# A change to a kernel

A Trainium2 kernel in raw Bass. Each change is traced through the code before it is run; then its result is given, and at the end why.

## The inputs

From the reference program:

~~~python
kernel_name = 'mk_seq_preln_d1_jaxref_r4_c3c013'
~~~

The reference program's inputs, by name, type and shape:

~~~text
L0_attn_x: float32 [4, 2048, 512]
L0_attn_time_maa_k: float32 [1, 1, 512]
L0_attn_time_maa_v: float32 [1, 1, 512]
L0_attn_time_maa_r: float32 [1, 1, 512]
L0_attn_time_maa_g: float32 [1, 1, 512]
L0_attn_time_decay: float32 [32, 1]
L0_attn_time_faaaa: float32 [32, 1]
L0_attn_Wr: float32 [512, 512]
L0_attn_Wk: float32 [512, 512]
L0_attn_Wv: float32 [512, 512]
L0_attn_Wg: float32 [512, 512]
L0_attn_Wo: float32 [512, 512]
L0_attn_gamma: float32 [512]
L0_attn_beta: float32 [512]
L0_ffn_W0: float32 [2048, 512]
L0_ffn_bias0: float32 [2048]
L0_ffn_W1: float32 [512, 2048]
L0_ffn_bias1: float32 [512]
~~~

## The kernel

This version passes the check below. Parts that the changes do not touch are left out, as marked.

~~~python
from contextlib import ExitStack
import numpy as np
import concourse.bass as bass
from concourse import mybir
F32, F16, I32, U16 = mybir.dt.float32, mybir.dt.float16, mybir.dt.int32, mybir.dt.uint16
ALU = mybir.AluOpType
ACT = mybir.ActivationFunctionType
AX = mybir.AxisListType
P = 128
C = 512
H, N = 32, 16
G = C // P
HID = 2048
Q = 64
BT, NT = 256, 2
# ... lines 16 to 18 left out
UNITS = 16
RING = 5
LN_EPS = 1e-5
GN_EPS = 1e-5 * 144
KS = 2.0 ** 10
# ... lines 24 to 31 left out
def rsqrt_step(eng, k, done, at, x, y, t):
# ... lines 33 to 36 left out
    elif k == 1:
        op = eng.tensor_scalar(y.bitcast(I32), t.bitcast(I32), -1.0, float(RSQRT_MAGIC), ALU.mult, ALU.add)
    elif k % 3 == 2:
        op = eng.tensor_tensor(t, y, y, ALU.mult)
    elif k % 3 == 0:
# ... lines 42 to 46 left out
STACK_PER = 16 * 3
STEADY = 3
BY_DMA = STEADY + 1
# ... lines 50 to 57 stand in the diff
    return PIECES * n + PREPARED_AT[n].index(place) if n < 2 and place in PREPARED_AT[n] else None
def rows(t):
    return slice(P * t, P * t + P)
def by_head(ap):
    return ap.rearrange("p (h d) -> p h d", h=H)
def program(nc, ctx, a, consts, x, out, wd, nb):
    def sb(name, shape, dt=F32, own=ctx):
        return own.enter_context(nc.sbuf_tensor(name, shape, dt))
    def ps(name, shape, dt=F32):
        return ctx.enter_context(nc.psum_tensor(name, shape, dt))
    def sem(name):
        return ctx.enter_context(nc.semaphore(name))
# ... lines 70 to 75 left out
    ident = sb("ident", [P, P])
    WT = sb("WT", [P, 5, 2, G, C], F16)
    rho = sb("rho", [P, 5])
    f_rho = sb("f_rho", [P, PIECES + 1])
    f_scl = sb("f_scl", [P, PIECES + 1])
# ... lines 81 to 108 left out
    mix = sb("mix", [P, 2, 2, G, BT], F16)
    B = ps("B", [P, C])
    YT = ps("YT", [P, 3, C])
    Y = YT[:, 0:2, :]
    T32 = YT[:, 2, :]
    F = ps("F", [P, 2, C])
# ... lines 115 to 123 stand in the diff
    s_w = [sem(f"s_w{t}") for t in range(RING)]
    s_e0, s_n, s_x, s_t = (sem(f"s_{v}") for v in ("e0", "n", "x", "t"))
    s_bn, s_va, s_rs, s_mean, s_xn, s_X, s_xT, s_carry, s_dx, s_mix, s_mh, s_ml = (
        sem(f"s_{v}") for v in ("bn", "va", "rs", "mean", "xn", "X", "xT", "carry", "dx", "mix", "mh", "ml"))
    s_xw, s_xwT = sem("s_xw"), sem("s_xwT")
    s_yw, s_ywT = sem("s_yw"), sem("s_ywT")
    s_pK, s_pR, s_pG, s_pV, s_kh, s_kl, s_rh, s_rl = (
        sem(f"s_{v}") for v in ("pK", "pR", "pG", "pV", "kh", "kl", "rh", "rl"))
    s_vh, s_vl, s_vw, s_vwh, s_vwl, s_kN, s_tg, s_gT = (
        sem(f"s_{v}") for v in ("vh", "vl", "vw", "vwh", "vwl", "kN", "tg", "gT"))
    s_sc, s_am, s_ah, s_al, s_av, s_in, s_kv, s_km, s_S, s_wsf, s_Sh, s_Sl, s_yi, s_y = (
        sem(f"s_{v}") for v in ("sc", "am", "ah", "al", "av", "in", "kv", "km", "S", "wsf", "Sh", "Sl", "yi", "y"))
    s_ylo = sem("s_ylo")
    s_sq, s_gs, s_gn, s_yn, s_yT, s_af, s_yg, s_ygh, s_ygl, s_Wo, s_x1, s_zero = (
        sem(f"s_{v}") for v in ("sq", "gs", "gn", "yn", "yT", "af", "yg", "ygh", "ygl", "Wo", "x1", "zero"))
    s_fbn, s_xh, s_fx, s_up, s_h, s_dn, s_e, s_o = (
        sem(f"s_{v}") for v in ("fbn", "xh", "fx", "up", "h", "dn", "e", "o"))
# ... lines 141 to 161 left out
        at = of_rows(first, last)
# ... lines 163 to 172 left out
        at = slice(EDGES[first], EDGES[last + 1])
# ... lines 174 to 179 left out
        at = slice(EDGES[kind], EDGES[kind + 1])
# ... lines 181 to 183 left out
        at = of_rows(*has(n))
        eng.wait_ge(s_rs, powers(n) + RSQRT_STEPS)
        eng.scalar_tensor_tensor(out=rs_n[:, at, :], in0=mv[:, at, :, 0], scalar=-1.0,
                                 in1=rs_r[:, :].rearrange("p (k c) -> p k c", k=2)[:, at, 0:NT],
                                 op0=ALU.mult, op1=ALU.mult).then_inc(s_mean, 1)
# ... lines 189 to 203 left out
    def act_norm(eng, n):
        eng.wait_ge(s_mean, n + 1)
        for t in range(NT):
            eng.activation(xa[:, t, :], xa[:, t, :], ACT.Identity, bias=rs_n[:, 0, t:t + 1],
                           scale=rs_r[:, t:t + 1]).then_inc(s_xn, 1)
    def act_xT(eng, n):
# ... lines 210 to 213 left out
        for t in range(NT):
            eng.wait_ge(s_X, NT * n + t + 1)
            src = T32 if t else B[:, :]
            eng.activation(xnT[:, :, 1 + P * t:1 + P * t + P], src.rearrange("p (g t) -> p g t", g=G),
                           ACT.Copy).then_inc(s_xT, 1)
    def halves(fp32):
        return fp32.bitcast(U16).rearrange("p a (b h) -> p a b h", h=2)
    def act_x_words(eng, n):
        eng.wait_ge(s_xn, NT * (n + 1))
        eng.wait_ge(s_al, 8 * (n - 1))
        for h in range(2):
            eng.activation(x_words[:, h * NT * C:(h + 1) * NT * C].rearrange("p (t c) -> p t c", t=NT),
                           halves(xa[:, :, :])[:, :, :, h], ACT.Copy).then_inc(s_xw, 1)
# ... lines 227 to 230 left out
    def act_x_join(eng, n):
# ... lines 232 to 235 left out
        src = x_wordsT.rearrange("p (h t g k) -> p h g t k", h=2, t=NT, g=G)
        dst = halves(xnT[:, :, 1:BT + 1]).rearrange("p g (t k) h -> p h g t k", t=NT)
        for h in range(2):
            eng.activation(dst[:, h], src[:, h], ACT.Copy).then_inc(s_xT, 1)
    def act_mix_hi(eng, n, m):
        eng.wait_ge(s_mix, 4 * n + m + 1)
        if m >= 2:
            eng.wait_ge((s_pK, s_pR)[m - 2], 2 * n + 2)
        elif due(2 * n):
            eng.wait_ge((s_pV, s_pG)[m], 2 * n)
        eng.activation(mix[:, m % 2, 0, :, :], mixf[:, m % 2, :, :], ACT.Copy).then_inc(s_mh, 1)
    def mix_lo(eng, n, m):
        eng.wait_ge(s_mh, 4 * n + m + 1)
        eng.tensor_tensor(mix[:, m % 2, 1, :, :], mixf[:, m % 2, :, :], mix[:, m % 2, 0, :, :],
                          ALU.subtract).then_inc(s_ml, 1)
    def pe_X(eng, n, t):
        eng.wait_ge(s_xn, NT * n + t + 1)
        dst = T32 if t else B
        for g in range(G):
            tr = eng.transpose(dst[:, rows(g)], xa[:, t, rows(g)], ident[:, :])
        tr.then_inc(s_X, 1)
    def place_of(j):
        if j < RING:
            return ring[:, j, :, :].rearrange("p k e -> p (k e)")
        if j < RING + 2:
            return hT[:, 8 * (j - RING):8 * (j - RING) + 8, :].rearrange("p k t -> p (k t)")
        return x1[:, 1, :, :].rearrange("p t c -> p (t c)").bitcast(F16)
# ... lines 263 to 280 stand in the diff
    def dve_power(eng, k, done, at, most, root, scale):
        if k > 0:
            eng.wait_ge(done, at + k)
        if k == 0:
            op = eng.tensor_scalar(root, most, 1e-24, None, ALU.max)
        elif k == 1:
            op = eng.tensor_scalar(root.bitcast(I32), root.bitcast(I32), 1, None, ALU.logical_shift_right)
        elif k == 2:
            op = eng.tensor_scalar(root.bitcast(I32), root.bitcast(I32), 1.0, float(SQRT_BIAS), ALU.mult, ALU.add)
        elif k == 3:
            op = eng.tensor_scalar(root.bitcast(I32), root.bitcast(I32), EXP_BITS, None, ALU.bitwise_and)
        elif k == 4:
            op = eng.reciprocal(scale, root)
        elif k == 5:
            op = eng.tensor_scalar(scale, scale, KS, None, ALU.mult)
# ... lines 296 to 299 left out
    s_wlo = sem("s_wlo")
    def dve_weight_lo(eng, u, half, src):
        at = 2 * ORDER.index(u) + half
        eng.wait_ge(s_wlo, at)
        two = slice(2 * half, 2 * half + 2)
        eng.scalar_tensor_tensor(out=WT[:, u, 1, two, :], in0=src, scalar=scl[:, u:u + 1],
                                 in1=WT[:, u, 0, two, :], op0=ALU.mult, op1=ALU.subtract).then_inc(s_wlo, 1)
    def prepare():
# ... lines 308 to 314 left out
        dist, after, same = (tabs[:, Q * k:Q * k + Q] for k in range(3))
# ... lines 316 to 323 left out
        diag = sb("diag", [P, NT * 8, Q], F32, own)
        tp = (F[:, :, :], own.enter_context(nc.psum_tensor("tp1", [P, 2, C], F32))[:, :, :], Y)
        landed = [own.enter_context(nc.semaphore(f"landed{u}")) for u in range(5)]
        s_tab, s_means, s_sum, s_all, s_tr, s_hi = (
            own.enter_context(nc.semaphore(f"s_{v}")) for v in ("tab", "means", "sum", "all", "tr", "hi"))
# ... lines 329 to 333 left out
        def load(eng, u):
            if u in (K_, R_):
                source = weights[u].rearrange("(b q e) c -> b e q c", b=G, q=4)
# ... lines 337 to 359 left out
        def act_hi(eng, u):
            eng.wait_ge(s_scl[u], POW2_PER - 1)
            for half in range(2):
                at = 2 * ORDER.index(u) + half
                eng.wait_ge(s_tr, at + 1)
                eng.activation(WT[:, u, 0, 2 * half:2 * half + 2, :], tp[at % 3], ACT.Identity,
                               scale=scl[:, u:u + 1]).then_inc(s_hi, 1)
# ... lines 367 to 566 left out
    vw32 = sb("vw32", [P, C])
    vw = sb("vw", [P, NT, 2, C], F16)
    gT = sb("gT", [P, 3, 2, BT])
    att32 = sb("att32", [P, 2, C])
    att = sb("att", [P, 2, 2, 2 * C], F16)
    kv = sb("kv", [P, C])
    S = sb("S", [P, C])
    Shl = sb("Shl", [P, 2, 2, C], F16)
# ... lines 575 to 578 left out
    ygT = sb("ygT", [P, G, BT])
    yg = sb("yg", [P, 2, G, BT], F16)
    f_bn = sb("f_bn", [P, NT, 6])
# ... lines 582 to 587 stand in the diff
    y_words = ygT[:, :, :].rearrange("p g t -> p (g t)").bitcast(U16)
    y_wordsT = y[:, :, :].rearrange("p t c -> p (t c)").bitcast(U16)
    def gate_at(n, half):
        return (2 * n + half) % 3
    def y_by_dma(n):
# ... lines 593 to 607 stand in the diff
    def dve_piece_most(eng):
        eng.wait_ge(s_psq, 2 * PIECES)
        eng.tensor_reduce(f_most[:, :], f_sum[:, PIECES:2 * PIECES], AX.X, ALU.max).then_inc(s_pm, 1)
    def dve_piece_scale(eng, k):
        eng.wait_ge(s_pall, k + 1)
        at = slice(PIECES, PIECES + 1) if k else slice(0, PIECES)
# ... lines 614 to 664 stand in the diff
            for i, (a, b) in enumerate(PASSES):
                for kk in range(G):
                    mm = eng.matmul(out[:, gg * BT:(gg + 1) * BT], WT[:, w, a, kk, rows(g)],
                                    mix[:, m % 2, b, kk, :], start=(i == 0 and kk == 0), stop=(i == 2 and kk == G - 1))
        return mm
# ... lines 670 to 672 left out
    def pe_K(eng, n, half):
        if due(n):
            eng.wait_ge(s_am, 8 * (n - 1) + 7 + half)
        pe_project_T(eng, sc[:, half, :], K_, n, 0, half).then_inc(s_pK, 1)
# ... lines 677 to 684 left out
            pe_project_T(eng, T32, R_, n, 1, 1).then_inc(s_pR, 1)
    def pe_V(eng, n, t):
        if due(NT * n):
# ... lines 688 to 693 stand in the diff
                                start=(i == 0 and kk == 0), stop=(i == 2 and kk == G - 1))
        mm.then_inc(s_pV, 1)
    def pe_yT(eng, n):
        p = n - 1
        if n < nb:
# ... lines 699 to 706 stand in the diff
                tr = eng.transpose(sc[:, t, rows(g)], y[:, t, rows(g)], ident[:, :])
            tr.then_inc(s_yT, 1)
    def pe_scores(eng, n, c):
# ... lines 710 to 717 stand in the diff
            if c:
                eng.wait_ge(s_am, 8 * n + 2 * (c - 1) + x + 1)
            for gg in range(2):
                g = 2 * x + gg
                for q in range(4):
                    for p in range(2):
                        head = slice(Q * p, Q * p + Q)
                        mm = eng.matmul(sc[Q * p:Q * p + Q, x, gg * BT + Q * q:gg * BT + Q * q + Q],
                                        kx[head, q, g, Q * c:Q * c + Q], rx[head, q, g, Q * c:Q * c + Q],
                                        start=True, stop=True)
            mm.then_inc(s_sc, 1)
    def pe_att_v(eng, n, t):
# ... lines 730 to 736 left out
        for q in range(16):
            at = 4 * N * (q % 8)
            for a in range(2):
                for cc in range(2):
                    pair = YT[Q * cc:Q * cc + Q, 2 * (q // 8), at:at + 4 * N]
                    if a == 0:
                        mm = eng.matmul(pair, att[:, cc, 0, Q * q:Q * q + Q], vbd[:, t, cc, :, :, N * q:N * q + N],
                                        start=True, stop=False)
                    else:
                        mm = eng.matmul(pair[:, 0:2 * N], att[:, cc, 1, Q * q:Q * q + Q],
                                        vbd[:, t, cc, 0, :, N * q:N * q + N], start=False, stop=True)
                    if q == 15 and a == 1:
                        mm.then_inc(s_av, 1)
    def pe_from_state(eng, n, t):
# ... lines 751 to 755 left out
        for g in range(G):
            for i, (a, b) in enumerate(PASSES):
                for cc in range(2):
                    at = P * t + Q * cc
                    mm = eng.matmul(Y[Q * cc:Q * cc + Q, 1, rows(g)], rT[:, a, g, at:at + Q],
                                    Shl[:, cc, b, rows(g)], start=(i == 0), stop=(i == 2))
                    if g == G - 1 and i == 2:
                        mm.then_inc(s_in, 1)
    def pe_kv(eng, n, t, ahead):
# ... lines 765 to 776 left out
        for g in range(G):
            for i, (a, b) in enumerate(PASSES):
                for cc in range(2):
                    part = slice(Q * cc, Q * cc + Q)
                    dst = Y[:, 1, rows(g)] if cc else T32[:, rows(g)]
                    mm = eng.matmul(dst, kN[part, a, g, t, :], vw[part, t, b, rows(g)],
# ... lines 783 to 794 left out
    def pe_Wo(eng, n, t):
# ... lines 796 to 804 left out
        for i, (a, b) in enumerate(PASSES):
            for kk in range(G):
                mm = eng.matmul(B[:, :], yg[:, a, kk, rows(t)], WT[:, O_, b, kk, :],
# ... lines 808 to 811 left out
    def pe_up(eng, n, j):
        f = n - 2
        use = UNITS * f + j
# ... lines 815 to 827 left out
        for i in range(2):
            for a in range(2):
                for kk in range(G):
                    mm = eng.matmul(up_place(f, j)[:, i * BT:(i + 1) * BT],
# ... lines 832 to 837 left out
    def pe_last_down(eng):
        f = nb - 1
        eng.wait_ge(s_h, NH * nb)
        for t, at, width, count in LAST_PARTS:
            for j in range(4, 8):
# ... lines 843 to 845 left out
                for i in range(2):
                    k = 2 * j + i
                    for a in range(2):
                        mm = eng.matmul(last_place(t, at, width), hT[:, k, rows(t)],
# ... lines 850 to 852 left out
    def pe_down_of_last(eng, j):
        f = nb - 1
        use = UNITS * f + 8 + j
        eng.wait_ge(s_w[use % RING], 16 * (use // RING + 1))
        eng.wait_ge(s_h, NH * f + 2 * j + 2)
        for i in range(2):
            k = 2 * j + i
            for t, at, width, _ in LAST_PARTS:
# ... lines 861 to 864 left out
                for a in range(2):
                    mm = eng.matmul(last_place(t, at, width), hT[:, k, rows(t)],
# ... lines 867 to 869 left out
    def pe_down(eng, f, j):
# ... lines 871 to 873 left out
        use = UNITS * f + 8 + j
        eng.wait_ge(s_w[use % RING], 16 * (use // RING + 1))
        if f == nb - 2:
            eng.wait_ge(s_h, NH * f + 2 * j + 2)
        for i in range(2):
            k = 2 * j + i
            for t in range(NT):
# ... lines 881 to 884 left out
                for a in range(2):
                    mm = eng.matmul(F[:, t, :], hT[:, k, rows(t)], ring[:, use % RING, i, a * C:(a + 1) * C],
                                    start=(k == 0 and a == 0), stop=(k == NH - 1 and a == 1))
        mm.then_inc(s_dn, 1)
# ... lines 889 to 906 left out
    def pe_step(eng, n):
        att_n, tail, ff, ahead, late = in_step(n)
# ... lines 909 to 925 left out
            pe_R(eng, n, 0)
        if late:
# ... lines 928 to 946 stand in the diff
            pe_V(eng, n, 1)
            pe_prepare(eng, n, "V1")
        if ff:
            pe_up(eng, n, 1)
        if tail and not y_by_dma(n - 1):
# ... lines 952 to 963 stand in the diff
        if ff:
            pe_up(eng, n, 4)
        if att_n:
            pe_scores(eng, n, 1)
            pe_prepare(eng, n, "sc1")
        if ff:
            pe_up(eng, n, 5)
        if att_n:
            pe_G(eng, n, 1, n < STEADY)
            pe_prepare(eng, n, "G1")
        if ff:
            pe_up(eng, n, 6)
        if att_n:
# ... lines 977 to 979 left out
            pe_prepare(eng, n, "sc2")
        if ff:
# ... lines 982 to 987 stand in the diff
            pe_down(eng, n - 2, 0)
        if att_n:
            pe_scores(eng, n, 3)
            pe_prepare(eng, n, "sc3")
        if ff:
# ... lines 993 to 995 left out
        if ff:
# ... lines 997 to 1000 left out
        if ff:
# ... lines 1002 to 1004 left out
        return eng.scalar_tensor_tensor(out=dst[:, 1, g2, :], in0=projected.rearrange("p (g t) -> p g t", g=2),
                                        scalar=1.0 / KS, in1=dst[:, 0, g2, :], op0=ALU.mult, op1=ALU.subtract)
    def dve_K_lo(eng, n, half):
        eng.wait_ge(s_kh, 2 * n + half + 1)
        dve_lo(eng, sc[:, half, :], kT, half).then_inc(s_kl, 1)
    def dve_R_lo(eng, n, half):
        eng.wait_ge(s_rh, 2 * n + half + 1)
        dve_lo(eng, T32 if half else B[:, :], rT, half).then_inc(s_rl, 1)
    def dve_variance(eng, n, t):
        eng.wait_ge(s_sq, NT * n + t + 1)
        eng.tensor_reduce(gn_s[:, t, :], by_head(ysq[:, :]), AX.X, ALU.add).then_inc(s_gs, 1)
# ... lines 1016 to 1022 left out
        at = NT + H * t
        eng.tensor_tensor(by_head(y[:, t, :]), by_head(y[:, t, :]),
                          rs_r[:, at:at + H].unsqueeze(2).to_broadcast([P, H, N]), ALU.mult).then_inc(s_yn, 1)
    def dve_gated(eng, n):
        eng.wait_ge(s_af, G * (n + 1))
        for half in range(2):
            g2 = slice(2 * half, 2 * half + 2)
            eng.tensor_tensor(ygT[:, g2, :], ygT[:, g2, :], gT[:, gate_at(n, half), :, :], ALU.mult).then_inc(s_yg, 1)
# ... lines 1031 to 1033 left out
        eng.scalar_tensor_tensor(out=x1[:, n % 2, t, :], in0=B[:, :], scalar=out_scale[:, 0:1],
                                 in1=x1[:, n % 2, t, :], op0=ALU.mult, op1=ALU.add).then_inc(s_x1, 1)
    def dve_carry(eng, n):
        eng.wait_ge(s_mix, 4 * n)
        eng.tensor_scalar(xnT[:, :, 0:1], xnT[:, :, BT:BT + 1], flag[:, n:n + 1], None, ALU.mult).then_inc(s_carry, 1)
    def dve_vw(eng, n, t):
# ... lines 1040 to 1045 stand in the diff
        eng.wait_ge(s_vh, NT * n + t + 1)
        for p in range(2):
            last = eng.scalar_tensor_tensor(
                out=vN[:, t, 1, p, :].rearrange("p (q d) -> p q d", d=N),
                in0=Y[:, t, :].rearrange("p (q a d) -> p a q d", a=2, d=N)[:, p], scalar=1.0 / KS,
                in1=vN[:, t, 0, p, :].rearrange("p (q d) -> p q d", d=N), op0=ALU.mult, op1=ALU.subtract)
        last.then_inc(s_vl, 1)
    def dve_weigh(eng, n, c):
        for x in range(2):
# ... lines 1055 to 1057 left out
            eng.tensor_tensor(att32[:, x, :], sc[:, x, :], wmask[:, 8 * x:8 * x + 8, :].rearrange("p q i -> p (q i)"),
                              ALU.mult).then_inc(s_am, 1)
    def dve_weights_lo(eng, n, c):
        for x in range(2):
            eng.wait_ge(s_ah, 8 * n + 2 * c + x + 1)
            eng.tensor_tensor(att[:, c % 2, 1, C * x:C * x + C], att32[:, x, :], att[:, c % 2, 0, C * x:C * x + C],
                              ALU.subtract).then_inc(s_al, 1)
    def dve_state(eng, n, c):
        eng.wait_ge(s_kv, NCH * n + c + 1)
        dst = kv[:, :].rearrange("p (g c) -> p g c", g=G)
        src = (Y[:, 1, :] if c % 2 else T32).rearrange("p (g c) -> p g c", g=G)
        mask = headmask[:, :].unsqueeze(1).to_broadcast([P, G, P])
        if c < NCH - 1:
            eng.tensor_tensor(dst, src, mask, ALU.mult).then_inc(s_km, 1)
# ... lines 1072 to 1089 left out
        at = gate_at(n, half)
        eng.scalar_tensor_tensor(out=gT[:, at, :, :], in0=gT[:, at, :, :], scalar=1.0,
                                 in1=B[:, :].rearrange("p (g t) -> p g t", g=2),
                                 op0=ALU.add, op1=ALU.mult).then_inc(s_gT, 1)
# ... lines 1094 to 1126 left out
        for i, (t, at, width, count) in enumerate(LAST_PARTS):
# ... lines 1128 to 1218 left out
    def dve_step(eng, n):
        att_n, tail, ff, ahead, late = in_step(n)
# ... lines 1221 to 1234 left out
        if n <= nb + 1:
# ... lines 1236 to 1260 left out
            for k in range(RSQRT_STEPS):
                dve_power_half(eng, n, k)
                if att_n:
                    if k == 1 and not early:
                        dve_K_lo(eng, n, 0)
                    elif k == 6:
                        dve_K_lo(eng, n, 1)
                    elif k == 8 and not early:
# ... lines 1269 to 1272 left out
            if tail:
                for t in range(NT):
                    dve_normalized(eng, n - 1, t)
# ... lines 1276 to 1302 stand in the diff
            dve_dx(eng, n + 1)
            for m in range(2):
# ... lines 1305 to 1331 stand in the diff
        if att_n:
# ... lines 1333 to 1339 stand in the diff
            dve_residual(eng, n - 1, 1)
            dve_f_stats(eng, n - 1)
    def act_project_hi(eng, projected, at, dst, half, src, made):
        eng.wait_ge(projected, at)
        eng.activation(dst[:, 0, 2 * half:2 * half + 2, :], src.rearrange("p (g t) -> p g t", g=2), ACT.Copy,
                       scale=1.0 / KS).then_inc(made, 1)
    def act_K_hi(eng, n, half):
        if due(n) and half == 0:
            eng.wait_ge(s_kx, STACK_PER * n)
            eng.wait_ge(s_kN, 16 * n)
        act_project_hi(eng, s_pK, 2 * n + half + 1, kT, half, sc[:, half, :], s_kh)
    def act_R_hi(eng, n, half):
        if due(n) and half == 0:
            eng.wait_ge(s_rx, STACK_PER * n)
            eng.wait_ge(s_in, NCH * n)
        act_project_hi(eng, s_pR, 2 * n + half + 1, rT, half, T32 if half else B[:, :], s_rh)
    def act_V_hi(eng, n, t):
# ... lines 1357 to 1359 left out
        eng.activation(vN[:, t, 0, :, :].rearrange("p a (q d) -> p a q d", d=N),
                       Y[:, t, :].rearrange("p (q a d) -> p a q d", a=2, d=N), ACT.Copy, scale=1.0 / KS).then_inc(s_vh, 1)
    def act_vw_hi(eng, n, t):
# ... lines 1363 to 1365 left out
        eng.activation(vw[:, t, 0, :], vw32[:, :], ACT.Copy).then_inc(s_vwh, 1)
    def act_gated(eng, n):
# ... lines 1368 to 1370 left out
        for g in range(G):
            dst = ygT[:, g, :].rearrange("p (t i) -> p t i", t=NT)
            eng.activation(dst, dst if y_by_dma(n) else sc[:, :, rows(g)], ACT.Identity, bias=bet[:, g:g + 1],
                           scale=gam[:, g:g + 1]).then_inc(s_af, 1)
    def act_y_words(eng, n):
        eng.wait_ge(s_yn, NT * (n + 1))
        eng.wait_ge(s_ygl, NT * n)
        for h in range(2):
            eng.activation(y_words[:, h * NT * C:(h + 1) * NT * C].rearrange("p (t c) -> p t c", t=NT),
                           halves(y[:, :, :])[:, :, :, h], ACT.Copy).then_inc(s_yw, 1)
    def act_y_join(eng, n):
        eng.wait_ge(s_ywT, 16 * (n + 2 - STEADY))
        src = y_wordsT.rearrange("p (h t g k) -> p h g t k", h=2, t=NT, g=G)
        dst = halves(ygT[:, :, :]).rearrange("p g (t k) h -> p h g t k", t=NT)
        for h in range(2):
            eng.activation(dst[:, h], src[:, h], ACT.Copy).then_inc(s_yT, 1)
    def act_gated_hi(eng, n):
# ... lines 1388 to 1390 left out
        for t in range(NT):
            eng.activation(yg[:, 0, :, rows(t)], ygT[:, :, rows(t)], ACT.Copy).then_inc(s_ygh, 1)
    def act_weights_hi(eng, n, c):
        if due(NCH * n + c - 1):
            eng.wait_ge(s_av, NCH * n + c - 1)
        for x in range(2):
            eng.wait_ge(s_am, 8 * n + 2 * c + x + 1)
            eng.activation(att[:, c % 2, 0, C * x:C * x + C], att32[:, x, :], ACT.Copy).then_inc(s_ah, 1)
    def act_state_hi(eng, n, c):
# ... lines 1400 to 1402 left out
        eng.activation(Shl[:, (c + 1) % 2, 0, :], S[:, :], ACT.Copy).then_inc(s_Sh, 1)
    def act_gate(eng, n, half):
# ... lines 1405 to 1408 left out
        eng.activation(gT[:, gate_at(n, half), :, :], B[:, :].rearrange("p (g t) -> p g t", g=2), ACT.Tanh,
                       scale=half_rho_g[:, 0:1]).then_inc(s_tg, 1)
    def act_square(eng, n, t):
        eng.wait_ge(s_y, NT * n + t + 1)
# ... lines 1413 to 1418 stand in the diff
        for t in range(NT):
            eng.activation(xh[:, t, :], x1[:, f % 2, t, :], ACT.Identity, bias=rs_n[:, 1, t:t + 1],
                           scale=rs_r[:, at + t:at + t + 1]).then_inc(s_xh, 1)
    def act_gelu(eng, n, j):
        f = n - 2
        if j == 0:
            if due(f):
                eng.wait_ge(s_dn, 8 * f)
# ... lines 1427 to 1433 stand in the diff
            eng.activation(hT[:, k, :], up_place(f, j)[:, i * BT:(i + 1) * BT], ACT.Gelu, bias=b0[:, k:k + 1],
                           scale=f_rho[:, j:j + 1]).then_inc(s_h, 1)
    def act_steady(eng, n, ahead):
        act_K_hi(eng, n, 0)
        act_K_hi(eng, n, 1)
        act_fnorm(eng, n - 2)
# ... lines 1440 to 1442 left out
        act_mix_hi(eng, n, 2)
        act_R_hi(eng, n, 0)
        act_R_hi(eng, n, 1)
        act_mix_hi(eng, n, 3)
# ... lines 1447 to 1492 left out
    def act_step(eng, n):
        att_n, tail, ff, ahead, late = in_step(n)
        if tail and y_by_dma(n - 1):
            act_steady(eng, n, ahead)
            return
# ... lines 1498 to 1541 stand in the diff
            act_V_hi(eng, n, 1)
            act_vw_hi(eng, n, 1)
            act_prepare(eng, n, "V1")
        if ff:
            act_gelu(eng, n, 1)
        if att_n and tail:
            act_gated(eng, n - 1)
        if ff:
            act_gelu(eng, n, 2)
# ... lines 1551 to 1558 stand in the diff
            act_gate(eng, n, 0)
            act_prepare(eng, n, "G0")
            act_state_hi(eng, n, 0)
        if att_n and tail:
            act_gated_hi(eng, n - 1)
        if ff:
            act_gelu(eng, n, 4)
        if att_n:
            act_weights_hi(eng, n, 1)
            act_prepare(eng, n, "sc1")
        if ahead:
            act_mix_hi(eng, n + 1, 0)
        if ff:
            act_gelu(eng, n, 5)
        if att_n:
            act_gate(eng, n, 1)
            act_prepare(eng, n, "G1")
        if ahead:
            act_mix_hi(eng, n + 1, 1)
        if ff:
# ... lines 1579 to 1581 left out
        if ff:
            act_gelu(eng, n, 7)
        if att_n:
# ... lines 1585 to 1590 stand in the diff
            act_state_hi(eng, n, 2)
            if n == 0:
                act_piece_square(eng, 1, 2, squares)
            act_weights_hi(eng, n, 3)
            act_prepare(eng, n, "sc3")
            if n == 0:
                act_piece_square(eng, 1, 3, squares)
            act_state_hi(eng, n, 3)
            if n == 0:
                act_piece_square(eng, 1, 4, squares)
            act_square(eng, n, 1)
    def pool_gated_lo(eng, n):
        for t in range(NT):
            eng.wait_ge(s_ygh, NT * n + t + 1)
            eng.tensor_tensor(yg[:, 1, :, rows(t)], ygT[:, :, rows(t)], yg[:, 0, :, rows(t)],
                              ALU.subtract).then_inc(s_ygl, 1)
    def pool_state_lo(eng, n, c):
        eng.wait_ge(s_Sh, NCH * n + c + 1)
        b = (c + 1) % 2
        eng.tensor_tensor(Shl[:, b, 1, :], S[:, :], Shl[:, b, 0, :], ALU.subtract).then_inc(s_Sl, 1)
    def pool_o(eng, f):
        for t in range(NT):
            eng.wait_ge(s_e, NT * f + t + 1)
            eng.tensor_tensor(x1[:, f % 2, t, :], e16[:, t, :], x1[:, f % 2, t, :], ALU.add).then_inc(s_o, 1)
    def pool_step(eng, n):
        att_n, tail, ff, ahead, late = in_step(n)
        if late and n < nb + 2:
            pool_o(eng, n - 3)
        if att_n:
            for t in range(NT):
                eng.wait_ge(s_vwh, NT * n + t + 1)
                eng.tensor_tensor(vw[:, t, 1, :], vw32[:, :], vw[:, t, 0, :], ALU.subtract).then_inc(s_vwl, 1)
# ... lines 1623 to 1629 left out
    def sp_weights(eng, use):
# ... lines 1631 to 1639 left out
        eng.dma_start(ring[:, use % RING, :, :], wd[use % UNITS].rearrange("p (k e) -> p k e", k=2)).then_inc(
            s_w[use % RING], 16)
    def sp_stack(eng, dst, src, which, landed):
        for i in range(3):
            eng.dma_start(dst[i:P:4, :, :, :], src[:, PASSES[i][which], :, :]).then_inc(landed, 16)
# ... lines 1645 to 1675 left out
        use = UNITS * (n - 2) - 4 + RING - 1
# ... lines 1677 to 1703 left out
    def sp_step(eng, n):
        att_n, tail, ff, ahead, late = in_step(n)
# ... lines 1706 to 1708 left out
        use = UNITS * (n - 2) - 4 + RING - 1
# ... lines 1710 to 1718 left out
        if n < nb and ff:
            sp_fx(eng, n - 2)
        if att_n:
            sp_kx(eng, n)
            sp_k_tokens(eng, n)
        if late:
# ... lines 1725 to 1738 stand in the diff
        if n == nb + 2:
            for i, (t, at, width, _) in enumerate(LAST_PARTS):
                eng.wait_ge(s_o, NT * (n - 3) + i + 1)
                eng.dma_start(out[NT * (n - 3) + t, :, at:at + width],
                              x1[:, (n - 3) % 2, t, at:at + width]).then_inc(s_st, 16)
        if ff:
# ... lines 1745 to 1752 stand in the diff
            p = n - 1
# ... lines 1754 to 1760 stand in the diff
        if n + 2 < nb:
            if n + 1 < BY_DMA:
                eng.wait_ge(s_X, NT * (n + 2))
# ... lines 1764 to 1783 stand in the diff
            for i in range(8, 16):
                sp_weights(eng, use + i)
    steps = range(nb + 3)
    with nc.Block() as block:
# ... lines 1788 to 1806 left out
        def _(eng):
            eng.memset(mean_of, 1.0 / P).then_inc(s_ones, 1)
# ... lines 1809 to 1836 left out
def kernel(**inputs):
# ... lines 1838 to 1850 left out
    wd = nc.dram_tensor("w_dram", (UNITS, P, 4 * C), F16, kind="Internal").ap()
# ... lines 1852 to 1855 left out
~~~

## The check

Each version is built for the chip and then run in the instruction-level simulator with its race detector on. The run must end, and the outputs must be finite and agree with the reference within bounds. A version can fail by a data race, a semaphore race, a deadlock, NaN or inf, wrong values, a read of memory that it has not written, or a refusal by the build. The simulator fills memory that was never written with NaN and refuses most reads of bytes that still belong to an earlier tile.

## Change 1, to the kernel above

~~~diff
--- before.py
+++ after.py
@@ -50,8 +50,8 @@
 K_, R_, V_, G_, O_ = range(5)
 ORDER = (K_, R_, V_, G_, O_)
 PIECES = 8
-PREPARED_AT = (("R1", "V0", "V1", "G0", "sc1", "G1", "sc2", "sc3"),
-               ("V0", "V1", "X1", "G0", "sc1", "G1", "sc2", "sc3"))
+PREPARED_AT = (("X", "V1", "sc0", "G0", "sc1", "G1", "sc2", "sc3"), ("V1", "sc0", "G0", "sc1", "G1", "sc2", "Wo0", "sc3"))
+DIAGONALS = 3
 SQRT_BIAS = 0x1FC00000
 POW2_PER = 7
 def piece(n, place):
@@ -115,9 +115,10 @@
     s_ident, s_const, s_maa, s_tin, s_b = (sem(f"s_{v}") for v in ("ident", "const", "maa", "tin", "b"))
     s_xa, s_st, s_kx, s_rx = (sem(f"s_{v}") for v in ("xa", "st", "kx", "rx"))
     s_raw = [sem(f"s_raw{t}") for t in range(PIECES)]
+    s_phT = [sem(f"s_phT{t}") for t in range(PIECES)]
     s_stash = [sem(f"s_stash{t}") for t in range(PIECES)]
-    s_psq, s_pm, s_pall, s_pscl, s_ptr, s_phi, s_plo = (
-        sem(f"s_{v}") for v in ("psq", "pm", "pall", "pscl", "ptr", "phi", "plo"))
+    s_psq, s_pm, s_pall, s_pscl, s_ptr, s_phi, s_plo, s_diag, s_minus = (
+        sem(f"s_{v}") for v in ("psq", "pm", "pall", "pscl", "ptr", "phi", "plo", "diag", "minus"))
     s_ones = sem("s_ones")
     s_xr = [sem(f"s_xr{t}") for t in range(2)]
     s_vbd = [sem(f"s_vbd{t}") for t in range(NT)]
@@ -263,18 +264,23 @@
     def raw_piece(j):
         return place_of(j).bitcast(F32)
     def parts_of(j):
-        return place_of(j).rearrange("p (k e) -> p k e", k=2)
+        return place_of(j)[:, 0:2 * C], place_of(j)[:, 2 * C:4 * C]
     def sp_raw(eng, n, j):
         if n == 0:
             source = W0[2 * P * j:2 * P * (j + 1), :]
         else:
-            eng.wait_ge(s_stash[j], 16)
+            eng.wait_ge(s_stash[j], 32)
             source = W1[:, 2 * P * j:2 * P * (j + 1)]
-        source = source.rearrange("(b p) c -> p b c", p=P)
-        eng.dma_start(raw_piece(j).rearrange("p (b c) -> p b c", b=2 if n == 0 else G), source).then_inc(s_raw[j], 16)
+        if n == 0:
+            eng.dma_start(raw_piece(j).rearrange("p (b c) -> p b c", b=2),
+                          source.rearrange("(b p) c -> p b c", p=P)).then_inc(s_raw[j], 16)
+        else:
+            for i in range(2):
+                eng.dma_start(raw_piece(j)[:, C * i:C * i + C].rearrange("p (b c) -> p b c", b=G),
+                              source[:, P * i:P * i + P].rearrange("(b p) c -> p b c", p=P)).then_inc(s_raw[j], 16)
     def act_piece_square(eng, n, j, squares):
         q = PIECES * n + j
-        eng.wait_ge(s_raw[j], 16 * (n + 1))
+        eng.wait_ge(s_raw[j], 48 if n else 16)
         if due(q):
             eng.wait_ge(s_psq, q)
         eng.activation(squares, raw_piece(j), ACT.Square, accum_out=f_sum[:, q:q + 1]).then_inc(s_psq, 1)
@@ -582,6 +588,7 @@
     xh = sb("xh", [P, NT, C], F16)
     xT = sb("xT", [P, NT, G, P], F16)
     e16 = sb("e16", [P, NT, C], F16)
+    minus_one = sb("minus_one", [P, P], F16)
     sc = ps("sc", [P, 2, C])
     x_words = att32[:, :, :].rearrange("p a c -> p (a c)").bitcast(U16)
     x_wordsT = att[:, 0, :, :].rearrange("p a c -> p (a c)").bitcast(U16)
@@ -593,15 +600,20 @@
         return STEADY <= n + 1 < nb
     def in_step(n):
         return n < nb, 1 <= n <= nb, 2 <= n <= nb + 1, n + 1 < nb, 3 <= n <= nb + 2
-    mean_of = xT[:, :, :, :].rearrange("p t g c -> p (t g c)").bitcast(F32)[:, 0:P]
-    piece_mean = sc[:, 0, 0:PIECES]
+    xT_words = xT[:, :, :, :].rearrange("p t g c -> p (t g c)").bitcast(F32)
+    mean_of = xT_words[:, 0:P]
+    diagonals = [xT_words[:, P * k + P:P * k + 2 * P] for k in range(DIAGONALS)]
+    piece_mean = Y[:, 1, 0:PIECES]
+    halves_of = [v[:, :, :].rearrange("p t c -> p (t c)") for v in (xh, e16)] + [vw32[:, :].bitcast(F16)]
+    def high(q):
+        return halves_of[q % PIECES % 3]
     def pe_piece_mean(eng, k):
         eng.wait_ge(s_ones, 1)
-        eng.wait_ge(s_kl, 2 * k + 2)
         if k == 0:
             eng.wait_ge(s_psq, PIECES)
             sums = f_sum[:, 0:PIECES]
         else:
+            eng.wait_ge(s_yi, NT)
             eng.wait_ge(s_pm, 1)
             sums = f_most[:, :]
         eng.matmul(piece_mean[:, 0:1] if k else piece_mean, mean_of, sums, start=True, stop=True).then_inc(s_pall, 1)
@@ -614,51 +626,68 @@
         most = piece_mean[:, 0:1] if k else piece_mean
         for i in range(POW2_PER):
             dve_power(eng, i, s_pscl, POW2_PER * k, most, f_rho[:, at], f_scl[:, at])
-    def piece_scale(q):
-        k = q // PIECES
-        at = q if q < PIECES else PIECES
-        return f_scl[:, at:at + 1], POW2_PER * k + POW2_PER - 1
+    def act_minus_one(eng):
+        eng.activation(minus_one[:, :], ident[:, :], ACT.Copy, scale=-1.0).then_inc(s_minus, 1)
+    def act_high(eng, q):
+        k = min(q, PIECES)
+        eng.wait_ge(s_pscl, POW2_PER * (q // PIECES) + POW2_PER - 1)
+        if q <= PIECES:
+            if k >= DIAGONALS:
+                eng.wait_ge(s_ptr, k - DIAGONALS + 1)
+            eng.activation(diagonals[k % DIAGONALS], ident[:, :], ACT.Identity, scale=f_scl[:, k:k + 1]).then_inc(s_diag, 1)
+        eng.wait_ge(s_raw[q % PIECES], 48 if q >= PIECES else 16)
+        j = q % PIECES
+        if j % 3 == 2:
+            eng.wait_ge(s_vwl, NT * (q // PIECES + 1))
+        if j >= 3:
+            eng.wait_ge(s_phT[j - 3], 16 * (q // PIECES + 1))
+        elif q >= PIECES:
+            eng.wait_ge(s_phT[(6, 7, 5)[j]], 16)
+        eng.activation(high(q), raw_piece(q % PIECES), ACT.Identity, scale=f_scl[:, k:k + 1]).then_inc(s_phi, 1)
     def pe_prepare(eng, n, place):
         q = piece(n, place)
         if q is None:
             return
-        j = q % PIECES
-        eng.wait_ge(s_raw[j], 16 * (n + 1))
+        k = min(q, PIECES)
+        eng.wait_ge(s_raw[q % PIECES], 48 if q >= PIECES else 16)
+        eng.wait_ge(s_minus, 1)
+        eng.wait_ge(s_diag, k + 1)
+        eng.wait_ge(s_phi, q + 1)
         if due(q):
             eng.wait_ge(s_plo, q)
         else:
             eng.wait_ge(s_wlo, 10)
         for i in range(2):
             for b in range(G):
-                if n == 0:
-                    src = raw_piece(j)[:, C * i + P * b:C * i + P * b + P]
-                else:
-                    src = raw_piece(j)[:, 2 * P * b + P * i:2 * P * b + P * i + P]
-                tr = eng.transpose(F[:, i, rows(b)], src, ident[:, :])
-        tr.then_inc(s_ptr, 1)
+                at = C * i + P * b
+                eng.matmul(F[:, i, rows(b)], raw_piece(q % PIECES)[:, at:at + P], diagonals[k % DIAGONALS],
+                           start=(b == 0), stop=False)
+            for b in range(G):
+                at = C * i + P * b
+                mm = eng.matmul(F[:, i, rows(b)], high(q)[:, at:at + P], minus_one[:, :],
+                                start=False, stop=(b == G - 1))
+        mm.then_inc(s_ptr, 1)
     def act_prepare(eng, n, place):
         q = piece(n, place)
         if q is None:
             return
-        scale, made = piece_scale(q)
-        eng.wait_ge(s_pscl, made)
         eng.wait_ge(s_ptr, q + 1)
-        eng.wait_ge(s_psq, PIECES * n + q % PIECES + 1)
-        eng.activation(parts_of(q % PIECES)[:, :, 0:C], F[:, :, :], ACT.Identity, scale=scale).then_inc(s_phi, 1)
-    def dve_prepare(eng, n, place):
-        q = piece(n, place)
-        if q is None:
-            return
-        scale, made = piece_scale(q)
-        eng.wait_ge(s_pscl, made)
-        eng.wait_ge(s_phi, q + 1)
-        parts = parts_of(q % PIECES)
-        eng.scalar_tensor_tensor(out=parts[:, :, C:2 * C], in0=F[:, :, :], scalar=scale, in1=parts[:, :, 0:C],
-                                 op0=ALU.mult, op1=ALU.subtract).then_inc(s_plo, 1)
+        eng.wait_ge(s_psq, q + 1)
+        eng.activation(parts_of(q % PIECES)[1], F[:, :, :].rearrange("p k c -> p (k c)"), ACT.Copy).then_inc(s_plo, 1)
+        if q % PIECES < PIECES - 2:
+            act_high(eng, q + 2)
+    def sp_high(eng, q):
+        eng.wait_ge(s_ptr, q + 1)
+        eng.wait_ge(s_psq, q + 1)
+        eng.dma_start_transpose(parts_of(q % PIECES)[0].rearrange("p (k c) -> p k c", c=P), high(q)).then_inc(
+            s_phT[q % PIECES], 16)
     def sp_prepared(eng, q):
+        j = q % PIECES
         eng.wait_ge(s_plo, q + 1)
-        j = q % PIECES
-        eng.dma_start(wd[q].rearrange("p (k e) -> p k e", k=2), parts_of(j)).then_inc(s_stash[j], 16)
+        eng.wait_ge(s_phT[j], 16 * (q // PIECES + 1))
+        for a in range(2):
+            eng.dma_start(wd[q].rearrange("p (k a c) -> p a k c", k=2, a=2)[:, a],
+                          parts_of(j)[a].rearrange("p (k c) -> p k c", k=2)).then_inc(s_stash[j], 16)
     def pe_project_T(eng, out, w, n, m, half):
         for gg in range(2):
             g = 2 * half + gg
@@ -688,6 +717,8 @@
             eng.wait_ge(s_yi if t else s_y, NT * n)
         elif t == 0:
             eng.wait_ge(s_wlo, 9)
+        if t == 1 and n < 2:
+            eng.wait_ge(s_pscl, POW2_PER * n + 1)
         for i, (a, b) in enumerate(PASSES):
             for kk in range(G):
                 mm = eng.matmul(Y[:, t, :], mix[:, 0, a, kk, rows(t)], WT[:, V_, b, kk, :],
@@ -699,8 +730,6 @@
             eng.wait_ge(s_kl, 2 * n + 2)
         else:
             eng.wait_ge(s_am, 8 * nb)
-        if n == 1:
-            eng.wait_ge(s_pscl, POW2_PER + 1)
         for t in range(NT):
             eng.wait_ge(s_yn, NT * p + t + 1)
             for g in range(G):
@@ -710,8 +739,6 @@
         if c == 0:
             eng.wait_ge(s_kx, STACK_PER * (n + 1))
             eng.wait_ge(s_rx, STACK_PER * (n + 1))
-            if n == 0:
-                eng.wait_ge(s_pscl, 1)
             if due(n) and not y_by_dma(n - 1):
                 eng.wait_ge(s_af, G * n)
         for x in range(2):
@@ -928,19 +955,18 @@
             pe_down(eng, n - 3, 6)
         if att_n:
             pe_R(eng, n, 1)
-            pe_prepare(eng, n, "R1")
+            if n == 0:
+                pe_piece_mean(eng, 0)
         if late:
             pe_down(eng, n - 3, 7)
         if att_n:
-            if n == 0:
-                pe_piece_mean(eng, 0)
             pe_mixed(eng, n, 2)
             pe_V(eng, n, 0)
             if n < STEADY:
                 pe_next_X(eng, n)
             if n == 1:
                 pe_piece_mean(eng, 1)
-            pe_prepare(eng, n, "V0")
+            pe_prepare(eng, n, "X")
         if ff:
             pe_up(eng, n, 0)
         if att_n:
@@ -952,12 +978,11 @@
             pe_yT(eng, n)
         if ff:
             pe_up(eng, n, 2)
-        if att_n:
-            pe_prepare(eng, n, "X1")
         if ff:
             pe_up(eng, n, 3)
         if att_n:
             pe_scores(eng, n, 0)
+            pe_prepare(eng, n, "sc0")
             pe_kv(eng, n, 0, n < STEADY)
             pe_G(eng, n, 0, n < STEADY)
             pe_prepare(eng, n, "G0")
@@ -982,6 +1007,7 @@
             pe_up(eng, n, 7)
         if tail:
             pe_Wo(eng, n, 0)
+            pe_prepare(eng, n, "Wo0")
         if att_n:
             pe_kv(eng, n, 1, n < STEADY)
         if ff:
@@ -1040,6 +1066,8 @@
         eng.wait_ge(s_pV, NT * n + t + 1)
         if due(NT * n + t):
             eng.wait_ge(s_vwl, NT * n + t)
+        if t == 0 and 1 <= n <= 2:
+            eng.wait_ge(s_phT[5], 16 * n)
         eng.tensor_tensor(by_head(vw32[:, :]), by_head(Y[:, t, :]), wk[:, :].unsqueeze(2).to_broadcast([P, H, N]),
                           ALU.mult).then_inc(s_vw, 1)
     def dve_V_lo(eng, n, t):
@@ -1276,27 +1304,24 @@
         if n > nb:
             dve_e(eng, n - 3)
         if att_n:
+            dve_R_lo(eng, n, 0)
+            dve_R_lo(eng, n, 1)
             if n == 0:
                 dve_piece_scale(eng, 0)
-            dve_R_lo(eng, n, 0)
-            dve_R_lo(eng, n, 1)
             if n == 1:
                 dve_piece_most(eng)
-            dve_prepare(eng, n, "R1")
             if late:
                 dve_e(eng, n - 3)
             dve_vw(eng, n, 0)
+            if n == 1:
+                dve_piece_scale(eng, 1)
             if ahead:
                 dve_carry(eng, n + 1)
             eng.tensor_scalar(wsf[:, :], ws[:, :], flag[:, n + 1:n + 2], None, ALU.mult).then_inc(s_wsf, 1)
             dve_V_lo(eng, n, 0)
-            if n == 1:
-                dve_piece_scale(eng, 1)
-            dve_prepare(eng, n, "V0")
             mix_lo(eng, n, 3)
             dve_vw(eng, n, 1)
             dve_V_lo(eng, n, 1)
-            dve_prepare(eng, n, "V1")
         if tail and not y_by_dma(n - 1):
             dve_gated(eng, n - 1)
         if ahead:
@@ -1305,27 +1330,22 @@
                 for g in range(G):
                     dve_mix(eng, n + 1, m, g)
         if att_n:
-            dve_prepare(eng, n, "X1")
             dve_weigh(eng, n, 0)
             dve_state(eng, n, 0)
             dve_weights_lo(eng, n, 0)
             dve_gate(eng, n, 0)
-            dve_prepare(eng, n, "G0")
             dve_weigh(eng, n, 1)
             dve_weights_lo(eng, n, 1)
-            dve_prepare(eng, n, "sc1")
             dve_state(eng, n, 1)
             if ahead:
                 mix_lo(eng, n + 1, 0)
             dve_gate(eng, n, 1)
-            dve_prepare(eng, n, "G1")
             dve_take_y(eng, n, 0)
             dve_weigh(eng, n, 2)
         if ahead:
             mix_lo(eng, n + 1, 1)
         if att_n:
             dve_weights_lo(eng, n, 2)
-            dve_prepare(eng, n, "sc2")
             dve_variance(eng, n, 0)
         if tail:
             dve_residual(eng, n - 1, 0)
@@ -1333,7 +1353,6 @@
             dve_state(eng, n, 2)
             dve_weigh(eng, n, 3)
             dve_weights_lo(eng, n, 3)
-            dve_prepare(eng, n, "sc3")
             dve_state(eng, n, 3)
             dve_take_y(eng, n, 1)
         if tail:
@@ -1413,6 +1432,8 @@
         eng.activation(ysq[:, :], y[:, t, :], ACT.Square).then_inc(s_sq, 1)
     def act_fnorm(eng, f):
         eng.wait_ge(s_mean, f + 4)
+        if f == 0:
+            eng.wait_ge(s_phT[6], 32)
         if due(f):
             eng.wait_ge(s_fx, 16 * f)
         at = EDGES[LATER]
@@ -1427,7 +1448,7 @@
             else:
                 eng.wait_ge(s_b, 32)
                 for k in range(RING, RING + 2):
-                    eng.wait_ge(s_stash[k], 32)
+                    eng.wait_ge(s_stash[k], 64)
         eng.wait_ge(s_up, 8 * f + j + 1)
         for i in range(2):
             k = 2 * j + i
@@ -1498,44 +1519,50 @@
         if n == nb:
             act_after_attention(eng, n)
             return
-        squares = xh[:, :, :].rearrange("p t c -> p (t c)")
+        squares = ygT[:, :, :].rearrange("p g t -> p (g t)").bitcast(F16)[:, 0:2 * C]
         if n == 0:
             for j in range(1, 3):
                 act_piece_square(eng, 0, j, squares)
+        if att_n:
+            act_K_hi(eng, n, 0)
+        if n == 0:
+            act_minus_one(eng)
+            act_piece_square(eng, 0, 3, squares)
+        if att_n:
+            act_mix_hi(eng, n, 2)
+            act_K_hi(eng, n, 1)
+        if n == 0:
+            act_piece_square(eng, 0, 4, squares)
+            act_piece_square(eng, 0, 5, squares)
         if n == 1:
             act_piece_square(eng, 1, 5, squares)
-        if att_n:
-            act_K_hi(eng, n, 0)
-        if n == 0:
-            act_piece_square(eng, 0, 3, squares)
+        if ff:
+            act_fnorm(eng, n - 2)
+        if att_n:
+            act_R_hi(eng, n, 0)
+            if n == 0:
+                act_piece_square(eng, 0, 6, squares)
+                act_piece_square(eng, 0, 7, squares)
+            act_mix_hi(eng, n, 3)
         if n == 1:
             act_piece_square(eng, 1, 6, squares)
         if att_n:
-            act_mix_hi(eng, n, 2)
-            act_K_hi(eng, n, 1)
-        if ff:
-            act_fnorm(eng, n - 2)
-        if att_n:
-            if n == 0:
-                act_piece_square(eng, 0, 4, squares)
-                act_piece_square(eng, 0, 5, squares)
-            if n == 1:
-                act_piece_square(eng, 1, 7, squares)
-            act_R_hi(eng, n, 0)
-            act_mix_hi(eng, n, 3)
-            if n == 0:
-                act_piece_square(eng, 0, 6, squares)
             act_R_hi(eng, n, 1)
-            if n == 0:
-                act_piece_square(eng, 0, 7, squares)
+        if n == 1:
+            act_piece_square(eng, 1, 7, squares)
         if ahead:
             act_norm(eng, n + 1)
-        if att_n:
-            act_prepare(eng, n, "R1")
+        if n == 0:
+            act_high(eng, 0)
+            act_high(eng, 1)
+        if att_n:
             act_V_hi(eng, n, 0)
             act_vw_hi(eng, n, 0)
             act_xT(eng, n + 1)
-            act_prepare(eng, n, "V0")
+            if n == 1:
+                act_high(eng, PIECES)
+                act_high(eng, PIECES + 1)
+            act_prepare(eng, n, "X")
         if ff:
             act_gelu(eng, n, 0)
         if att_n:
@@ -1551,8 +1578,8 @@
         if ff and not att_n:
             act_gelu(eng, n, 3)
         if att_n:
-            act_prepare(eng, n, "X1")
             act_weights_hi(eng, n, 0)
+            act_prepare(eng, n, "sc0")
         if ff and att_n:
             act_gelu(eng, n, 3)
         if att_n:
@@ -1585,6 +1612,7 @@
             act_weights_hi(eng, n, 2)
             act_prepare(eng, n, "sc2")
             act_square(eng, n, 0)
+            act_prepare(eng, n, "Wo0")
             if n == 0:
                 act_piece_square(eng, 1, 0, squares)
                 act_piece_square(eng, 1, 1, squares)
@@ -1725,14 +1753,12 @@
             sp_weights(eng, use + 3)
         if att_n:
             sp_rx(eng, n)
-        if n == 0:
-            sp_prepared(eng, 0)
         if late:
             sp_weights(eng, use + 4)
         if att_n:
             sp_vbd(eng, n, 0)
-        if n == 0:
-            sp_prepared(eng, 1)
+        if n < 2:
+            sp_high(eng, PIECES * n)
         if late and n < nb + 2:
             eng.wait_ge(s_o, NT * (n - 2))
             eng.dma_start(x_rows(out, n - 3), x1[:, (n - 3) % 2, :, :]).then_inc(s_st, 16)
@@ -1745,8 +1771,9 @@
             sp_weights(eng, use + 5)
         if att_n:
             sp_vbd(eng, n, 1)
-        if n == 0:
-            sp_prepared(eng, 2)
+        if n < 2:
+            sp_high(eng, PIECES * n + 1)
+            sp_prepared(eng, PIECES * n)
         if ff:
             sp_weights(eng, use + 6)
         if tail:
@@ -1754,7 +1781,7 @@
             if due(p - 1):
                 eng.wait_ge(s_st, 16 * (p - 1))
             if p == 1:
-                eng.wait_ge(s_stash[RING + 2], 32)
+                eng.wait_ge(s_stash[RING + 2], 64)
             eng.dma_start(x1[:, p % 2, :, :], x_rows(x, p)).then_inc(s_xr[p % 2], 16)
         if ff:
             sp_weights(eng, use + 7)
@@ -1764,20 +1791,19 @@
             else:
                 eng.wait_ge(s_xw, 2 * (n + 2 - BY_DMA))
             eng.dma_start(xa[:, :, :], x_rows(x, n + 2)).then_inc(s_xa, 16)
+        if n < 2:
+            for j in range(2, PIECES):
+                sp_high(eng, PIECES * n + j)
+                sp_prepared(eng, PIECES * n + j - 1)
+                if n == 0:
+                    sp_raw(eng, 1, j - 2)
+            sp_prepared(eng, PIECES * n + PIECES - 1)
         if n == 0:
-            sp_raw(eng, 1, 0)
-            sp_prepared(eng, 3)
-            sp_raw(eng, 1, 1)
-            sp_raw(eng, 1, 2)
-            for j in range(4, PIECES):
-                sp_prepared(eng, j)
-                sp_raw(eng, 1, j - 1)
+            sp_raw(eng, 1, PIECES - 2)
             sp_raw(eng, 1, PIECES - 1)
         if n == 1:
             for j in range(PIECES):
-                sp_prepared(eng, PIECES + j)
-            for j in range(PIECES):
-                eng.wait_ge(s_stash[j], 32)
+                eng.wait_ge(s_stash[j], 64)
                 if j < RING:
                     sp_weights(eng, j)
         if ff:
~~~

### Trace

1. Inventory in diff order.
- `PREPARED_AT` is rewritten; step 0 now starts with place "X", and step 1 starts with "V1". `DIAGONALS = 3` is new.
- Semaphores `s_phT[0..7]`, `s_diag` and `s_minus` are added.
- `parts_of` becomes two contiguous halves. `sp_raw` for n = 1 becomes two DMAs, so `s_raw` reaches 48; the waits on `s_stash` now ask for 32 and 64.
- `minus_one` [P, P] F16 is added. `piece_mean` moves from `sc` to `Y[:, 1]`. `diagonals` use `xT`, and `high` uses `xh`, `e16` and `vw32`.
- `act_minus_one`, `act_high` and `sp_high` are new. `pe_prepare` becomes matmuls into `F`, `act_prepare` writes the low half, and `dve_prepare` is removed.
- Waits move in `pe_V`, `pe_yT`, `pe_scores`, `dve_vw`, `act_fnorm` and `act_gelu`.
- The PE, DVE, ACT and SP step orders change, and `squares` moves to `ygT`.

2. Sizes. `xT` holds 2·4·128 = 1024 F16, or 512 fp32. `mean_of` takes 0:128, and diagonals k = 0..2 take 128:512, which fills it exactly. `vw32` [P, 512] fp32 viewed as F16 gives 1024 elements. `raw_piece` is 2048 F16 = 1024 fp32, so `high(q)` and `raw_piece` match in shape. `squares` is `ygT` (1024 fp32, 2048 F16) cut to 1024. All fit.

3. Raw and stash counts. In n = 0, one DMA brings `s_raw[j]` to 16. `sp_raw(1, j)` waits `s_stash[j]` ≥ 32, two DMAs of 16, then adds 32, giving 48. Could the late increments satisfy a wait for 16? The stash follows `s_plo`, which follows the PE reads and the high copy of the same piece, so those waits are already past. The second stash brings 64, which matches `eng.wait_ge(s_stash[j], 64)`. Every wait asks for a full total, as a DMA semaphore requires.

4. Rotation of `high`. j mod 3 gives xh, e16, vw32, xh, e16, vw32, xh, e16. For j = 3 the wait is `s_phT[0]`, the previous user of xh. For q = 8, 9, 10 the tuple `(6, 7, 5)` names the last users of xh, e16 and vw32. `sp_high` itself waits `s_ptr` ≥ q+1, so `s_phT` also covers the PE read. The reuse order is sound.

5. `vw32` has other users: `dve_vw` writes it, `act_vw_hi` and Pool read it. Protection is `if j % 3 == 2: eng.wait_ge(s_vwl, NT * (q // PIECES + 1))` in `act_high`, and `s_phT[5]` in `dve_vw`. Is the ACT wait reachable where it stands? `act_high(2)` needs `s_vwl` ≥ 2·(0+1) = 2.

6. Who issues `act_high(2)`? `act_prepare` ends with `if q % PIECES < PIECES - 2: act_high(eng, q + 2)`. In step 0, place "X" has index 0, so q = 0 and the call is `act_high(eng, 2)`. Inside it, `s_pscl` ≥ 6 can be met; k = 2 < 3 so no `s_ptr` wait; the diagonal is written; `s_raw[2]` ≥ 16 can be met. Then j = 2 gives `wait_ge(s_vwl, 2)`.

7. Who raises `s_vwl`? Pool's loop does: for t in 0, 1 it waits `s_vwh` ≥ t+1 and then its `tensor_tensor` adds 1. The second increment needs `s_vwh` ≥ 2. `act_vw_hi` adds one per call, so `s_vwh` = 2 needs `act_vw_hi(eng, 0, 1)`. The count of one per t agrees with `dve_vw`, which waits `NT * n + t` for the same single buffer.

8. ACT order in step 0, from the hunk and the printed lines after it: `act_high(0)`, `act_high(1)`, `act_V_hi(0, 0)`, `act_vw_hi(0, 0)`, `act_xT(1)`, `act_prepare("X")` containing `act_high(2)`, and only then `act_V_hi(0, 1)`, `act_vw_hi(0, 1)`, `act_prepare("V1")`. `ff` is false at n = 0, so nothing else intervenes. The ScalarE queue is strict FIFO (the Trainium skill's page "PSUM — Partial Sum Buffer"), so the blocked wait holds back `act_vw_hi(0, 1)`.

9. Could another path provide the second increment? Pool stops at `s_vwh` ≥ 2 with `s_vwl` = 1. DVE's `dve_vw(0, 1)` needs only `s_vwl` ≥ 1 and runs, raising `s_vw` to 2, but no engine other than ACT makes `s_vwh`. The cycle is ACT wait `s_vwl` 2 → Pool wait `s_vwh` 2 → ACT instruction behind the wait. It depends on no timing.

10. Step 1 for comparison. "X" is absent from the second tuple, so q = 8 is taken at "V1", after `act_vw_hi(1, 1)`. There `act_high(10)` waits `s_vwl` ≥ 4, reachable. Only step 0 has the inverted order.

11. Could the stall occur earlier, before the run even arrives there? `act_high(0)` waits `s_pscl` 6, from `dve_piece_scale(0)` after both `dve_R_lo`. Those need `s_rh` from `act_R_hi`, placed before. `pe_piece_mean(0)` needs `s_psq` 8, and squares 1..7 stand ahead of `act_high(0)` on ACT. `pe_prepare("X")` needs `s_minus` 1, `s_diag` 1 and `s_phi` 1, all issued. So ACT reaches `act_high(2)`.

12. Could a race be met first? `piece_mean` in `Y[:, 1]` shares a bank with `tp[2]` from preparation, and the piece mean now comes before `pe_V`'s `s_wlo` 9. The order of the last weight's DVE reads against the step-0 mixes is in left-out lines, so this stays possible only. Against `pe_V(0, 1)`, the new `s_pscl` ≥ 1 covers the DVE read of the mean; `pe_V(0, 0)` writes the other bank. At n = 1, `s_yi` ≥ 2 precedes the overwrite.

13. Removed DVE preparation leaves ACT alone writing the low half, after `s_ptr` and `s_psq`. `F` is freed by `s_plo` ≥ q before the next piece. The matmul group opens once per bank with `start=(b == 0)`; later column blocks find cleared bits and overwrite, then the minus-high pass adds. That is the intended arithmetic.

14. Weighing. The certain fault is the step-0 wait cycle over `s_vwl` and `s_vwh`. The `Y` bank reuse is a lesser, unproved risk. The forecast is that ACT, Pool and then every dependent engine stop in step 0, and the kernel deadlocks.

Verdict before the run: it deadlocks (chance of passing: 3 in 100).

### Result

The version failed with a data race.

~~~text
PsumBankConflict: PSUM bank conflict (core 0): PE WRITE(YT) and the earlier DVE READ(YT) both use PSUM bank 2, partitions 0-31, and nothing orders them: the earlier instruction is DVE instruction #97 and engine PE is only synchronized with DVE instructions through #96.
Prior Instruction I-29373 : DVE TensorScalarPtr wait:S[s_wlo]>=8 out=[dt.float16@WT_set+18432:[[20480, 128], [1, 1024]]] in=[dt.float32@YT_set:[[1536, 128], [1, 1024]], dt.float32@scl_set+4:[[5, 128], [1, 1]], dt.float16@WT_set+16384:[[20480, 128], [1, 1024]]] op0=AluOpType.mult reverse0=False op1=AluOpType.subtract reverse1=False apply_transpose=False is_tensor_scalar_addr=False is_scalar_tensor_tensor=True is_tensor_tensor_scan=False negate_second_output=False  update:S[s_wlo]++1
Current Instruction I-2960 :  PE Matmult wait:S[s_psq]>=8 out=[dt.float32@YT_set+512:[[1536, 128], [1, 8]]] in=[dt.float32@f_sum_set:[[16, 128], [1, 8]], dt.float32@xT_set:[[512, 128], [1, 128]]] start_tensor_calc=True stop_tensor_calc=True tile_size=(128, 128) tile_position=(0, 0)  update:S[s_pall]++1
~~~

## Trying a fix

Step 12 left this open: DVE #97, `O_` half 0, waits `s_wlo` 8, reads `tp[2]` and raises 9; PE's mean at `Y[:, 1]` knows DVE only through #96. It needs `s_wlo` 9 itself. The deadlock of steps 5 to 9 lies behind; `act_prepare` "X" moves past `act_vw_hi`.

~~~diff
--- before.py
+++ after.py
@@ -612,4 +612,5 @@
         if k == 0:
             eng.wait_ge(s_psq, PIECES)
+            eng.wait_ge(s_wlo, 9)
             sums = f_sum[:, 0:PIECES]
         else:
@@ -1563,5 +1564,4 @@
                 act_high(eng, PIECES)
                 act_high(eng, PIECES + 1)
-            act_prepare(eng, n, "X")
         if ff:
             act_gelu(eng, n, 0)
@@ -1569,4 +1569,5 @@
             act_V_hi(eng, n, 1)
             act_vw_hi(eng, n, 1)
+            act_prepare(eng, n, "X")
             act_prepare(eng, n, "V1")
         if ff:
~~~

Count 9 is raised by the named read itself, and the preparation does not depend on the mean. After the move, `act_high(2)` asks for `s_vwl` 2 only once both `act_vw_hi` calls stand ahead of it. PE issues `pe_V(0, 1)` before it needs `s_plo` 1, so no new cycle appears. Left-out readers of `xh`, `e16`, `xT` and `vw32`, and the new transposes, remain the risk. Chance of passing: 72 in 100.

The patched version passed the check.

The run confirms that with both edits the check passes; the patched version was not run on a chip. The wait for `s_wlo` 9 cures the race. That the preparation does not wait for the mean rests on left-out lines; the patched run, which ended, bears it out. No run tested the move of `act_prepare` "X" alone, so that hunk rests on the printed order. In step 0, piece 0's low half and `act_high(2)` now come behind `act_V_hi(0, 1)` and `act_vw_hi(0, 1)`.

## Why change 1 failed

By the Trainium skill's PSUM page, two engines' accesses to one bank and quadrant need an order. Before the change `piece_mean` lay in `sc`, and `pe_prepare(eng, n, "R1")` ahead of it already waited `s_wlo` 10. For the second fault: an in-order engine must not wait for a count that needs its own later instruction.

A chip would be exposed too. Overlap raises `PSUM_COLLISION`, and an early matmul could overwrite eight columns before the low part of the first half of `O_` is computed. Whether the overlap occurs depends on timing (not run).

The trace in hindsight. Step 12 had the right pair and let it go: "this stays possible only". It left the question to left-out lines, though the printed ones already point to the missing order: `tp[at % 3]` puts `at` = 8 on `Y`, and `pe_V` waits `s_wlo` 9 before it writes there, while `pe_piece_mean` runs ahead of it without that wait. The checker asks for a proven order, not for overlap in time.

Step 14 then ranked the deadlock first. Step 11 already showed otherwise: `act_high(0)` needs `s_pscl`, hence the piece mean's write, so PE reaches the race before ScalarE can reach `act_high(2)`.

The cycle in steps 6 to 9 follows from the printed code. The patched version lacks it, since `act_prepare(eng, n, "X")` now stands after `act_vw_hi(eng, n, 1)`. No run shows the deadlock itself.

To carry over. When a small PSUM result moves to another bank and ahead of that bank's usual first writer, check that the new write carries the wait which guarded that writer, or is ordered after the bank's earlier accesses in another way. With two faults found, trace which one the other depends on before ranking them.
